# A change to a kernel

A Trainium2 kernel in raw Bass. Each change is traced through the code before it is run; then its result is given, and at the end why.

## The inputs

From the reference program:

~~~python
kernel_name = 'mk_recurrent_d2_jaxref_r8_273d60'
~~~

The reference program's inputs, by name, type and shape:

~~~text
L0_attn_x: float32 [2, 1024, 128]
L0_attn_w_qkv: float32 [128, 3072]
L0_attn_b_qkv: float32 [3072]
L0_attn_w_out: float32 [1024, 128]
L0_attn_b_out: float32 [128]
L0_ffn_router_w: float32 [128, 16]
L0_ffn_router_bias: float32 [16]
L0_ffn_expert_gate_w: float32 [15, 128, 64]
L0_ffn_expert_up_w: float32 [15, 128, 64]
L0_ffn_expert_down_w: float32 [15, 64, 128]
L0_ffn_conv_w: float32 [64, 128, 3]
L0_ffn_shared_up_w: float32 [128, 64]
L0_ffn_shared_down_w: float32 [64, 128]
L1_attn_gamma: float32 [128]
L1_attn_w_qkv: float32 [128, 3072]
L1_attn_w_out: float32 [1024, 128]
L1_ffn_w1_w: float32 [512, 128]
L1_ffn_w1_s: float32 [512]
L1_ffn_w2_w: float32 [512, 128]
L1_ffn_w2_s: float32 [512]
L1_ffn_h1_w: float32 [512, 512]
L1_ffn_h1_s: float32 [512]
L1_ffn_h2_w: float32 [512, 512]
L1_ffn_h2_s: float32 [512]
L1_ffn_w3_w: float32 [128, 512]
L1_ffn_w3_s: float32 [128]
~~~

## The kernel

This version passes the check below. Parts that the changes do not touch are left out, as marked.

~~~python
import math
from contextlib import ExitStack
import concourse.bass as bass
from concourse import mybir
F32 = mybir.dt.float32
F32R = mybir.dt.float32r
ACT = mybir.ActivationFunctionType
ALU = mybir.AluOpType
AX_X = mybir.AxisListType.X
P = 128
SEQS, LEN = 2, 1024
TOKENS = SEQS * LEN
CH = 512
CHUNKS = TOKENS // CH
HALVES = LEN // CH
HEADS, HD = 16, 64
PAIRS = HEADS // 2
STEPS = SEQS * PAIRS
KT = LEN // P
TT = CH // P
EXPERTS = 16
EPAIRS = EXPERTS // 2
HALO = 2
# ... lines 24 to 30 stand in the diff
RMS_EPS = 1e-12
SCALE = HD ** -0.5
CW = 128
LO = 32
KB = 1024
W_QK = 2 * P
W_V = W_QK + P
class Place:
    def __init__(self, nc, ctx, tag=""):
        self.nc, self.ctx, self.tag = nc, ctx, tag
    def sb(self, name, shape, dt=F32):
        return self.ctx.enter_context(self.nc.sbuf_tensor(self.tag + name, shape, dt))
    def ps(self, name, shape):
        return self.ctx.enter_context(self.nc.psum_tensor(self.tag + name, shape, F32))
    def sem(self, name):
        return self.ctx.enter_context(self.nc.semaphore(self.tag + name))
    def banks(self, *tiles):
        with ExitStack() as ctx:
            return [ctx.enter_context(self.nc.psum_tensor(n, shape, F32)) for n, shape in tiles]
class Region:
    def __init__(self, nc, start):
        self.nc, self.at = nc, -(-start // 32) * 32
    def sb(self, name, shape, dt=F32):
        t = self.nc.alloc_sbuf_tensor_at(name, shape, dt, offset=self.at)
        self.at += -(-4 * math.prod(shape[1:]) // 32) * 32
        return t
class Const:
    pass
def tile(t):
    return slice(t * P, t * P + P)
def first_norm(nc, c, a, x, xn, eps, weights_t, moe_w, sel, head_w, s_in, s_in2, s_head):
    with ExitStack() as ctx:
        at = Place(nc, ctx)
        SENT = 8
        ALL = TOKENS // P
# ... lines 66 to 70 left out
        top = at.sb("top", [P, ALL])
        sh = at.sb("sh", [P, ALL, EXPERTS])
        ex = at.sb("ex", [P, ALL, EXPERTS])
        sm = at.sb("sm", [P, ALL])
# ... lines 75 to 81 left out
        mask = at.sb("mask", [P, ALL, EXPERTS])
# ... lines 83 to 90 left out
        s_raw, s_l = at.sem("s_raw"), at.sem("s_l")
        s_fill, s_mean, s_cen, s_sq, s_var, s_sd, s_rs = (
            at.sem(n) for n in ("s_fill", "s_mean", "s_cen", "s_sq", "s_var", "s_sd", "s_rs"))
        s_spread, s_cur, s_logits, s_keep, s_lg, s_whi = (
            at.sem(n) for n in ("s_spread", "s_cur", "s_logits", "s_keep", "s_lg", "s_whi"))
        s_route, s_rex, s_turn, s_pad = (at.sem(n) for n in ("s_route", "s_rex", "s_turn", "s_pad"))
# ... lines 97 to 99 left out
        def quarter(t, i):
            size = t.shape[1] // CHUNKS
            return t[:, i * size:(i + 1) * size]
        def wide(v):
            return v[:, :].unsqueeze(2).to_broadcast([P, ALL, EXPERTS])
        with nc.Block() as block:
            @block.sync
            def _(sp):
                for i in range(2):
                    sp.dma_start(x[:, i, :], a["x"][:, i * CH:i * CH + CH]).then_inc(s_in, 16)
                sp.dma_start(c.ident[:, :], a["ident"]).then_inc(s_in, 16)
                for i in range(2, CHUNKS):
                    sp.dma_start(x[:, i, :], a["x"][:, i * CH:i * CH + CH]).then_inc(s_in2, 16)
                sp.dma_start(c.cols[:, :], a["cols"]).then_inc(s_in2, 16)
                sp.dma_start(rw[:, :], a["rw"]).then_inc(s_l, 16)
                sp.dma_start(rb[:, :, :], a["rb"].rearrange("p (t n) -> p t n", t=TT)).then_inc(s_l, 16)
# ... lines 116 to 123 stand in the diff
                pool.memset(eps[:, :], LN_EPS).then_inc(s_fill, 1)
                pool.memset(c.ones[:, :], 1.0)
                pool.memset(xn[:, 0, 0:HALO], 0.0)
                pool.memset(xn[:, HALVES, 0:HALO], 0.0)
                pool.memset(pr[:, :, EXPERTS:], -2.0)
                pool.memset(cm[:, :, EXPERTS + 1:LO], 0.0)
                pool.memset(cm[:, :, LO + EXPERTS:], 0.0)
                pool.memset(cm[:, :, EXPERTS:EXPERTS + 1], 1.0).then_inc(s_fill, 1)
                pool.wait_ge(s_raw, 16 * (len(raw) + 1))
                for i in range(CHUNKS):
                    pool.tensor_copy(quarter(sel, i), quarter(sel_raw, i))
                    for n, (hi, _) in moe_w.items():
# ... lines 136 to 143 left out
            def _(pe):
# ... lines 145 to 181 left out
            def _(act):
                act.wait_ge(s_fill, 1)
                for first in (0, 2):
                    both = (first, first + 1)
                    for i in both:
                        act.wait_ge(s_cen, i + 1)
                        act.activation(squares[i % 2][:, :], centred[i % 2][:, :], ACT.Square).then_inc(s_sq, 1)
                    for i in both:
                        act.wait_ge(s_var, i + 1)
                        act.activation(norm[i % 2][:, :], n_ps[i % 2][:, 0:TT], ACT.Sqrt, bias=eps[:, :]).then_inc(s_sd, 1)
                    for i in both:
                        act.wait_ge(s_cur, i + 1)
                        act.activation(xn[:, i, HALO:], cur[i % 2][:, :], ACT.Copy).then_inc(s_keep, 1)
                act.wait_ge(s_route, ROUTE["sh"])
                act.activation(ex[:, :, :], sh[:, :, :], ACT.Exp).then_inc(s_rex, 1)
            @block.vector
            def _(dve):
                for first in (0, 2):
# ... lines 200 to 204 left out
                    for i in both:
                        dve.wait_ge(s_sd, i + 1)
                        dve.reciprocal(inverse[i % 2][:, :], norm[i % 2][:, :]).then_inc(s_rs, 1)
# ... lines 208 to 220 left out
                dve.reduce_max(top[:, :], lg[:, :, :], AX_X).then_inc(s_route, 1)
                dve.wait_ge(s_route, ROUTE["sh0"])
                dve.tensor_tensor(sh[:, :, :], lg[:, :, :], wide(top), ALU.subtract).then_inc(s_route, 1)
                dve.wait_ge(s_rex, 1)
                dve.reduce_sum(sm[:, :], ex[:, :, :], AX_X).then_inc(s_route, 1)
                dve.wait_ge(s_route, ROUTE["sm"])
                dve.reciprocal(rsm[:, :], sm[:, :]).then_inc(s_route, 1)
                dve.wait_ge(s_route, ROUTE["rsm"])
                dve.tensor_tensor(pr[:, :, E], ex[:, :, :], wide(rsm), ALU.mult).then_inc(s_route, 1)
                dve.wait_ge(s_route, ROUTE["pr"])
                dve.sem_inc(s_pad, 1)
# ... lines 232 to 237 left out
                dve.sem_inc(s_pad, 1)
# ... lines 239 to 241 left out
                dve.reduce_sum(two[:, :], m8[:, :, 0:2], AX_X).then_inc(s_route, 1)
                dve.wait_ge(s_route, ROUTE["two"])
                dve.tensor_scalar(two_eps[:, :], two[:, :], 1e-6, None, ALU.add).then_inc(s_route, 1)
                dve.wait_ge(s_route, ROUTE["two_eps"])
                dve.reciprocal(rtwo[:, :], two_eps[:, :]).then_inc(s_route, 1)
                dve.tensor_scalar(mask[:, :, :], rep[:, :, E], 0.0, None, ALU.is_lt).then_inc(s_route, 1)
                dve.wait_ge(s_route, ROUTE["mask"])
                dve.tensor_tensor(wt[:, :, :], mask[:, :, :], pr[:, :, E], ALU.mult).then_inc(s_route, 1)
                dve.wait_ge(s_route, ROUTE["wt"])
                dve.tensor_tensor(cw[:, :, :], wt[:, :, :], wide(rtwo), ALU.mult).then_inc(s_route, 1)
                dve.wait_ge(s_route, ROUTE["cw"])
                dve.tensor_copy(cm[:, :, E].bitcast(F32R), cw[:, :, :]).then_inc(s_route, 1)
                dve.wait_ge(s_route, ROUTE["hi"])
                dve.tensor_tensor(cm[:, :, LO:LO + EXPERTS].bitcast(F32R), cw[:, :, :], cm[:, :, E], ALU.subtract)\
                   .then_inc(s_route, 1)
# ... lines 257 to 460 stand in the diff
    g_ps, u_ps, w_ps = ([t[:, :] for t in banks[2 * i:2 * i + 2]] for i in range(3))
    y_ps, n_ps = (t[:, :] for t in banks[6:])
    x_hi, x_lo = ([only.sb(f"xm_{part}{i}", [P, HALO + CH], F32R) for i in range(2)] for part in ("hi", "lo"))
    sg, su = ([only.sb(f"{n}{i}", [P, CH]) for i in range(2)] for n in ("sg", "su"))
    RING = 4
    h = [only.sb(f"h{i}", [P, CH]) for i in range(RING)]
    h_hi, h_lo = ([only.sb(f"h{i}{part}", [P, CH], F32R) for i in range(RING)] for part in ("hi", "lo"))
    gcol = keep.sb("gcol", [P, 1])
    own, gate, res, new = (keep.sb(n, [P, CH]) for n in ("own", "gate", "res", "new"))
    centred, squares, rsquares = (keep.sb(n, [P, CH]) for n in ("n1cen", "n1sq", "r1sq"))
    norm, inverse, rnorm, rclip, rinverse = (keep.sb(n, [P, TT]) for n in ("n1norm", "n1inv", "r1norm", "r1clip", "r1inv"))
    s_g, s_u, s_w, s_sg, s_su, s_h, s_hhi, s_hlo, s_y = (
        at.sem(n) for n in ("s_g", "s_u", "s_w", "s_sg", "s_su", "s_h", "s_hhi", "s_hlo", "s_y"))
    s_xhi, s_xlo, s_w8, s_own, s_sum, s_gate, s_gated, s_new = (
        at.sem(n) for n in ("s_xhi", "s_xlo", "s_w8", "s_own", "s_sum", "s_gate", "s_gated", "s_new"))
    s_mean, s_cen, s_sq, s_var, s_sd, s_rs, s_spread, s_xn = (
        at.sem(n) for n in ("s_mean", "s_cen", "s_sq", "s_var", "s_sd", "s_rs", "s_spread", "s_xn"))
    s_rsq, s_rvar, s_rsd, s_rclip, s_rrs, s_rspread, s_xr, s_xrhi, s_xrlo = (
        at.sem(n) for n in ("s_rsq", "s_rvar", "s_rsd", "s_rclip", "s_rrs", "s_rspread", "s_xr", "s_xrhi", "s_xrlo"))
    s_gcol = at.sem("s_gcol")
    ALL = CHUNKS * EPAIRS
# ... lines 482 to 519 left out
    def scalar_norm(act, kn, name):
        if name == "gate":
            act.wait_ge(s_sum, kn + 1)
# ... lines 523 to 526 left out
        elif name == "sd":
            act.wait_ge(s_var, kn + 1)
            act.activation(norm[:, :], n_ps[:, 0:TT], ACT.Sqrt, bias=eps[:, :]).then_inc(s_sd, 1)
        elif name == "rsq":
            act.wait_ge(s_xn, kn + 1)
            act.activation(rsquares[:, :], xn[:, kn, now], ACT.Square).then_inc(s_rsq, 1)
        elif name == "rsd":
            act.wait_ge(s_rvar, kn + 1)
            act.activation(rnorm[:, :], n_ps[:, 0:TT], ACT.Sqrt).then_inc(s_rsd, 1)
        elif name == "xr_hi":
            act.wait_ge(s_xr, kn + 1)
            act.activation(xr_hi[:, kn, :], xr[:, kn, :], ACT.Copy).then_inc(s_xrhi, 1)
    def vector_norm(dve, kn, name):
        if name == "sum":
            dve.wait_ge(s_y, (kn + 1) * EPAIRS)
            dve.wait_ge(s_own, kn + 1)
            dve.tensor_tensor(res[:, :], own[:, :], y_ps, ALU.add).then_inc(s_sum, 1)
        elif name == "gated":
            dve.wait_ge(s_gate, kn + 1)
            dve.scalar_tensor_tensor(out=new[:, :], in0=c.y[:, kn * CH:kn * CH + CH], scalar=c.cols[:, 0:1],
                                     in1=gate[:, :], op0=ALU.add, op1=ALU.mult).then_inc(s_gated, 1)
# ... lines 548 to 661 left out
    def gpsimd(pool, n):
        k, e = n // EPAIRS, n % EPAIRS
        t = n - 1
        if 0 <= t < ALL:
            r = t % RING
            if t >= RING:
                pool.wait_ge(s_y, t - RING + 1)
            pool.wait_ge(s_hhi, t + 1)
            pool.tensor_tensor(h_lo[r][:, :], h[r][:, :], h_hi[r][:, :].bitcast(F32), ALU.subtract).then_inc(s_hlo, 1)
        if e == 2 and k + 1 < CHUNKS:
            pool.wait_ge(s_xhi, k + 2)
            pool.tensor_tensor(x_lo[(k + 1) % 2][:, :], xn[:, k + 1, :], x_hi[(k + 1) % 2][:, :].bitcast(F32),
                               ALU.subtract).then_inc(s_xlo, 1)
# ... lines 675 to 677 left out
    s.s_y, s.s_sum, s.s_own, s.s_h, s.s_sg, s.s_su = s_y, s_sum, s_own, s_h, s_sg, s_su
    s.s_cen, s.s_sd, s.s_xn, s.s_rsd, s.s_xr, s.s_xrlo = s_cen, s_sd, s_xn, s_rsd, s_xr, s_xrlo
    return s
def second_attention(nc, c, e, a, xr, xr_hi, xr_lo, early, pairs, late, at):
    s = Const()
    w_raw = early.sb("w_raw", [P, PAIRS, W_V])
    wo = early.sb("wo", [P, PAIRS, P])
# ... lines 685 to 693 left out
    RING = 6
    prob = late.sb("prob", [P, RING, 2, CH])
    acc = late.sb("acc", [P, HALVES, 2, CH])
    o_sum, rden, o_n = (late.sb(n, [P, HALVES, CH]) for n in ("o_sum", "rden", "o_n"))
    st_ps, mx_ps, o_ps, pj_ps = at.banks(("st_ps", [P, 2, 2, CH]), ("mx_ps", [P, 2, CH]), ("o_ps", [P, CH]),
                                         ("pj_ps", [P, CH]))
    s_fill, s_rowfill, s_w, s_wo, s_whi, s_wlo = (
        at.sem(n) for n in ("s_fill", "s_rowfill", "s_w1", "s_wo", "s_whi1", "s_wlo"))
    s_pj, s_first = at.sem("s_pj"), at.sem("s_first")
# ... lines 703 to 705 left out
        at.sem(n) for n in ("s_hi", "s_lo", "s_v", "s_den", "s_osum", "s_rcp", "s_on", "s_out"))
# ... lines 707 to 741 left out
    def rows(h):
        return slice(HD * h, HD * h + HD)
# ... lines 744 to 778 left out
    def tensor_unit(pe, q, u):
# ... lines 780 to 789 left out
        if u[0] == "qk":
            _, t, half = u
# ... lines 792 to 840 left out
    def tensor_scores(pe, m, slot):
        half, j = slot // KT, slot % KT
        if j == 0:
            pe.wait_ge(s_max, 2 * m + half + 1)
        if m or slot >= 2:
            pe.wait_ge(s_exp, 16 * m + slot - 1)
        st = st_ps[:, slot % 2, :, :]
        qh, ql, kh, kl = (t[m % 2] for t in (q_hi, q_lo, k_hi, k_lo))
        for h in range(2):
            pe.matmul(st[:, h, :], kh[rows(h), tile(j)], qh[rows(h), half_of(half)], start=True, stop=False)
        for h in range(2):
            pe.matmul(st[:, h, :], kh[rows(h), tile(j)], ql[rows(h), half_of(half)], start=False, stop=False)
        for h in range(2):
            pe.matmul(st[:, h, :], kl[rows(h), tile(j)], qh[rows(h), half_of(half)], start=False, stop=False)
        for h in range(2):
            mm = pe.matmul(st[:, h, :], minus[rows(h), :], q_max[rows(h), half_of(half)], start=False, stop=True)
        mm.then_inc(s_st, 1)
    def tensor_outputs(pe, m, slot):
        half, j = slot // KT, slot % KT
# ... lines 860 to 890 left out
    def tensor(pe, m, b):
        first, second = maximum(m, b, 0), maximum(m, b, 1)
# ... lines 893 to 917 left out
    def scalar_unit(act, q, u):
        if u[0] == "qk":
            _, t, half = u
# ... lines 921 to 944 left out
    def scalar_begin(act):
        scalar_unit(act, 0, QK[0])
        scalar_unit(act, 0, QK[1])
        e.scalar(act, e.ALL)
        scalar_unit(act, 0, QK[2])
        scalar_unit(act, 0, QK[3])
        e.scalar_norm(act, LAST, "gate")
        act.wait_ge(e.s_y, e.ALL)
        scalar_unit(act, 0, ("v", 0))
        scalar_unit(act, 0, ("v", 1))
# ... lines 955 to 980 left out
    def vector_low(dve, q, u):
        _, t, half = u
# ... lines 983 to 986 left out
        half = u[1]
# ... lines 988 to 992 left out
        half = u[1]
# ... lines 994 to 1010 left out
    def vector_invert(dve, m, b, place):
        if (b, place) not in INVERT:
            return
        half, n, ahead = INVERT[b, place]
# ... lines 1015 to 1019 left out
        part = rden[:, half, tile(n)]
# ... lines 1021 to 1027 left out
    def vector_begin(dve):
        vector_low(dve, 0, QK[0])
        vector_low(dve, 0, QK[1])
        dve.wait_ge(s_rowfill, 2)
        vector_maxima(dve, 0, 0)
        vector_maxima(dve, 0, 1)
        vector_low(dve, 0, QK[2])
        vector_maxima(dve, 0, 2)
        vector_maxima(dve, 0, 3)
        e.vector_norm(dve, LAST, "sum")
        vector_low(dve, 0, QK[3])
        for n in range(4, 8):
            vector_maxima(dve, 0, n)
        dve.wait_ge(s_wo, 16 * (2 + PAIRS))
        vector_spread_max(dve, 0, ("tr", 0))
        vector_maxima(dve, 0, 8)
        vector_maxima(dve, 0, 9)
    def vector(dve, m, b):
        first, second = maximum(m, b, 0), maximum(m, b, 1)
# ... lines 1047 to 1070 left out
    def gpsimd(pool, m, slot):
        half, j = slot // KT, slot % KT
        if j == 0:
            return
        new, total = prob[:, (16 * m + slot) % RING, :, :], acc[:, half, :, :]
        if j == 1:
            old = prob[:, (16 * m + slot - 1) % RING, :, :]
            if m:
                pool.wait_ge(s_pj, count_of[m - 1, ("den", half)])
        else:
            old = total
            pool.wait_ge(s_acc, ADDS * m + 7 * half + j - 1)
        pool.wait_ge(s_exp, 16 * m + slot + 1)
        pool.tensor_tensor(total, old, new, ALU.add).then_inc(s_acc, 1)
    s.BATCHES = BATCHES
    s.sync, s.tensor, s.scalar, s.vector, s.gpsimd = sync, tensor, scalar, vector, gpsimd
    s.tensor_begin, s.scalar_begin, s.vector_begin = tensor_begin, scalar_begin, vector_begin
    s.vector_start, s.gpsimd_start = vector_start, gpsimd_start
    s.scalar_split, s.vector_split = scalar_split, vector_split
    s.s_pj, s.s_st, s.s_exp, s.s_mxr, s.s_pv, s.s_acc = s_pj, s_st, s_exp, s_mxr, s_pv, s_acc
# ... lines 1091 to 1094 left out
def last_network(nc, c, e, t2, a, x, xn, out, raw, at, token_places, weight_place, pair_place, raw_place, late_place):
# ... lines 1096 to 1102 left out
    RING = 3
# ... lines 1104 to 1109 left out
    BANKS = 7
    bank = at.banks(*((f"bank{i}", [P, CH]) for i in range(BANKS + 1)))
# ... lines 1112 to 1114 left out
    s_xhi, s_xlo, s_last, s_gate, s_mul, s_fin, s_store = (
        at.sem(n) for n in ("s_xhim", "s_xlom", "s_last", "s_gatem", "s_mul", "s_fin", "s_store"))
# ... lines 1117 to 1121 left out
    def use(k, layer, m, second=0):
# ... lines 1123 to 1146 left out
    def bank_free(pe, b, n):
# ... lines 1148 to 1155 left out
        k, layer, m, second = used((n - 1) * BANKS + b)
# ... lines 1157 to 1165 left out
        for second, w in ((0, "m1"), (1, "m2")):
# ... lines 1167 to 1294 left out
def experts_to_end(nc, c, a, x, xn, xr, xr_hi, xr_lo, eps, weights_t, moe_w, sel, out, XR, FIRST, HEAD):
    with ExitStack() as ctx:
        at = Place(nc, ctx)
        only = Region(nc, HEAD)
# ... lines 1299 to 1317 left out
        with nc.Block() as block:
            @block.sync
            def _(sp):
                t2.sync(sp)
                end.sync_raw(sp)
                end.sync_out(sp)
            @block.tensor
            def _(pe):
# ... lines 1326 to 1352 left out
            def _(act):
# ... lines 1354 to 1379 left out
            def _(dve):
# ... lines 1381 to 1413 left out
            def _(pool):
                t2.gpsimd_start(pool)
                for n in range(e.ALL + 1):
                    e.gpsimd(pool, n)
                for m in range(STEPS):
                    for slot in range(16):
                        t2.gpsimd(pool, m, slot)
                        if slot % 2 and split_at(m, slot // 2) is not None:
                            end.gpsimd_split(pool, split_at(m, slot // 2))
def two_layers(nc, a, out):
    with ExitStack() as ctx:
        at = Place(nc, ctx)
        c = Const()
        c.ident = at.sb("ident", [P, P])
# ... lines 1428 to 1430 left out
        c.cols = at.sb("cols", [P, 2 + 4 * HT + 1 + 1])
        x = at.sb("x", [P, CHUNKS, CH])
        xn = at.sb("xn", [P, CHUNKS, HALO + CH])
        eps = at.sb("eps", [P, 1])
        XR = nc.sbuf_base
        xr = at.sb("xr", [P, CHUNKS, CH])
        xr_hi, xr_lo = (at.sb(n, [P, CHUNKS, CH], F32R) for n in ("xr_hi", "xr_lo"))
        FIRST = nc.sbuf_base
        weights_t = at.sb("weights_t", [CW, CHUNKS, CH], F32R)
        moe_w = {n: [at.sb(f"{n}_{part}", [P, size], F32R) for part in ("hi", "lo")] for n, size in MOE_W.items()}
        sel = at.sb("sel", [CW, (EPAIRS + 1) * P], F32R)
        HEAD = nc.sbuf_base
# ... lines 1443 to 1452 stand in the diff
    import concourse.bacc as bacc
    from concourse.bass_utils import run_bass_kernel_spmd
    i = {k: np.asarray(v) for k, v in inputs.items()}
    f = np.float32
    a = {"x": i["L0_attn_x"].reshape(TOKENS, P).T}
    w = i["L0_attn_w_qkv"].reshape(P, HEADS, 3, HD)
    b = i["L0_attn_b_qkv"].reshape(HEADS, 3, HD)
    a["wq0"] = w[:, :, 0].reshape(P, -1)
    a["wkv0"] = w[:, :, 1:].reshape(P, -1)
    a["bq0"] = b[:, 0].reshape(PAIRS, P).T
    a["bkv0"] = b[:, 1:].reshape(HEADS, P).T
    a["wo0"] = i["L0_attn_w_out"].reshape(PAIRS, P, P).transpose(1, 0, 2).reshape(P, -1)
# ... lines 1465 to 1484 left out
    cols = [i["L0_attn_b_out"][:, None], i["L1_attn_gamma"][:, None]]
# ... lines 1486 to 1496 left out
    for e in range(EXPERTS):
        rows = [e, LO + e] if e < EXPERTS - 1 else [EXPERTS]
# ... lines 1499 to 1503 left out
    pos = np.zeros((LEN, HD), f)
# ... lines 1505 to 1507 left out
    tokens = np.arange(P) // HEADS
# ... lines 1509 to 1519 left out
~~~

## The check

Each version is built for the chip and then run in the instruction-level simulator with its race detector on. The run must end, and the outputs must be finite and agree with the reference within bounds. A version can fail by a data race, a semaphore race, a deadlock, NaN or inf, wrong values, a read of memory that it has not written, or a refusal by the build. The simulator fills memory that was never written with NaN and refuses most reads of bytes that still belong to an earlier tile.

## Change 1, to the kernel above

~~~diff
--- before.py
+++ after.py
@@ -24,7 +24,7 @@
 HID = 512
 HT = HID // P
 MOE_W = {"wg": EPAIRS * P, "wu": EPAIRS * P, "wd": EPAIRS * P, "wc": HALO * P}
-HEAD_W = {"wq0": PAIRS * P, "wkv0": HEADS * P, "wo0": PAIRS * P, "bq0": PAIRS, "bkv0": HEADS, "pos": LEN, "mask": P}
+HEAD_W = {"wo": (2, PAIRS, P), "bq": (2, PAIRS), "bk": (HEADS,), "bv": (HEADS,), "pos": (LEN,), "mask_h": (P,)}
 MLP_W = {"m1": (1, HID), "m2": (1, HID), "h1": (HT, HID), "h2": (HT, HID), "m3": (HT, P)}
 LOWEST = -3.0e38
 LN_EPS = 1e-5
@@ -116,8 +116,7 @@
                 for n, t in raw.items():
                     sp.dma_start(t[:, :], a[n]).then_inc(s_raw, 16)
                 sp.dma_start(sel_raw[:, :], a["sel"]).then_inc(s_raw, 16)
-                for n, t in head_w.items():
-                    sp.dma_start(t[:, :], a[n]).then_inc(s_head, 16)
+                load_head(sp, a, head_w, s_head)
             @block.gpsimd
             def _(pool):
                 pool.memset(c.mean[:, :], 1.0 / P)
@@ -257,204 +256,340 @@
                 for i in range(CHUNKS):
                     dve.wait_ge(s_turn, i + 1)
                     dve.tensor_copy(weights_t[:, i, :], t_ps[:, i * TT:i * TT + TT, :].rearrange("p t n -> p (t n)"))
-def head_attention(nc, c, a, xn, w, s_head):
+def load_head(sp, a, w, s_head):
+    sp.dma_start(w.wq[:, :, :], a["wq0"].rearrange("k (h n) -> k h n", n=HD)).then_inc(s_head, 16)
+    sp.dma_start(w.wkv[:, :, :], a["wkv0"].rearrange("k (h n) -> k h n", n=P)).then_inc(s_head, 16)
+    sp.dma_start(w.mask_h[:, :], a["mask"].rearrange("(t h) n -> h t n", h=HEADS)).then_inc(s_head, 16)
+    for s in range(SEQS):
+        rows = slice(HD * s, HD * s + HD)
+        sp.dma_start(w.bk[rows, :], a["bkv0"][0:HD, :]).then_inc(s_head, 16)
+        sp.dma_start(w.bv[rows, :], a["bkv0"][HD:P, :]).then_inc(s_head, 16)
+        sp.dma_start(w.pos[rows, :], a["pos"][0:HD, :]).then_inc(s_head, 16)
+        for odd in range(2):
+            of = slice(HD * odd, HD * odd + HD)
+            sp.dma_start(w.bq[rows, odd, :], a["bq0"][of, :]).then_inc(s_head, 16)
+            sp.dma_start(w.wo[rows, odd, :, :], a["wo0"][of, :].rearrange("d (p n) -> d p n", n=P)).then_inc(s_head, 16)
+HEAD_LOADS = 3 + 3 * SEQS + 4 * SEQS
+def head_attention(nc, c, xn, w, s_head, at):
+    s = Const()
     BLK = 128
-    BLOCKS = TOKENS // BLK
-    GROUPS = 4
-    G = 8
-    PER_BLOCK = BLK // (GROUPS * G)
-    TURNS = BLOCKS * PER_BLOCK
-    with ExitStack() as ctx:
-        at = Place(nc, ctx, "ha_")
-        wq, wkv, wo = (w[n][:, :].rearrange("k (h n) -> k h n", n=P) for n in ("wq0", "wkv0", "wo0"))
-        bq, bkv, mask, pos = w["bq0"], w["bkv0"], w["mask"], w["pos"]
-        q = [at.sb(f"q{i}", [P, BLK * HEADS]) for i in range(2)]
-        kv = [at.sb(f"kv{i}", [P, BLK * HEADS]) for i in range(2)]
-        masked = [at.sb(f"masked{i}", [P, GROUPS, P]) for i in range(2)]
-        top = [at.sb(f"top{i}", [P, GROUPS]) for i in range(2)]
-        shift = [at.sb(f"shift{i}", [P, GROUPS]) for i in range(2)]
-        total = [at.sb(f"total{i}", [P, GROUPS]) for i in range(4)]
-        rtotal = [at.sb(f"rtotal{i}", [P, GROUPS]) for i in range(4)]
-        ex = [at.sb(f"ex{i}", [P, GROUPS, P]) for i in range(4)]
-        prob = [at.sb(f"prob{i}", [P, GROUPS, P]) for i in range(4)]
-        prob_t = [at.sb(f"prob_t{i}", [P, GROUPS, P]) for i in range(2)]
-        v_t = [at.sb(f"v_t{i}", [P, GROUPS, HD]) for i in range(4)]
-        o = [at.sb(f"o{i}", [P, PAIRS, BLK]) for i in range(2)]
-        pj_ps = [at.ps(f"pj_ps{i}", [P, 4, BLK]) for i in range(2)]
-        s_ps = [at.ps(f"s_ps{i}", [P, GROUPS, P]) for i in range(2)]
-        v_ps, p_ps = at.ps("v_ps", [P, GROUPS, P]), at.ps("p_ps", [P, GROUPS, P])
-        o_ps, y_ps = at.ps("o_ps", [P, GROUPS, G * PAIRS]), at.ps("y_ps", [P, BLK])
-        s_pj, s_pjout = at.sem("s_pj"), at.sem("s_pjout")
-        s_score, s_vturn, s_top, s_shift, s_ex, s_vt = (
-            at.sem(n) for n in ("s_score", "s_vturn", "s_top", "s_shift", "s_ex", "s_vt"))
-        s_rt, s_norm, s_pturn, s_pt, s_o, s_oc = (at.sem(n) for n in ("s_rt", "s_norm", "s_pturn", "s_pt", "s_o", "s_oc"))
-        s_y, s_yc = at.sem("s_y"), at.sem("s_yc")
-        s_zero, s_pad = at.sem("s_zero"), at.sem("s_pad")
-        UNITS = 6
-        UNIT_AT = {0: (0, 1), 1: (2, 3), 2: (4, 5)}
-        def x_of(b):
-            return xn[:, b // TT, HALO + (b % TT) * BLK:HALO + (b % TT + 1) * BLK]
-        def pos_of(b):
-            return pos[:, (b % (LEN // BLK)) * BLK:(b % (LEN // BLK) + 1) * BLK]
-        def group(n, g):
-            t = n % PER_BLOCK
-            return tile(t * GROUPS + g)
-        def units(n):
-            b = n // PER_BLOCK + 1
-            return [(b, u) for u in UNIT_AT.get(n % PER_BLOCK, ())] if b < BLOCKS else []
-        with nc.Block() as block:
-            @block.tensor
-            def _(pe):
-                def project(b, u):
-                    n = b * UNITS + u
-                    if n >= 2:
-                        pe.wait_ge(s_pjout, n - 1)
-                    for j in range(4):
-                        lhs = wq[:, 4 * u + j, :] if u < 2 else wkv[:, 4 * (u - 2) + j, :]
-                        mm = pe.matmul(pj_ps[n % 2][:, j, :], lhs, x_of(b), start=True, stop=True)
-                    mm.then_inc(s_pj, 1)
-                pe.wait_ge(s_head, 16 * len(w))
-                for u in range(UNITS):
-                    project(0, u)
-                for n in range(TURNS + 4):
-                    b = n // PER_BLOCK
-                    if n < TURNS:
-                        if n % PER_BLOCK == 0:
-                            if n == 0:
-                                pe.wait_ge(s_zero, 1)
-                            pe.wait_ge(s_pjout, (b + 1) * UNITS)
-                        if n >= 2:
-                            pe.wait_ge(s_top, n - 1)
-                        for g in range(GROUPS):
-                            mm = pe.matmul(s_ps[n % 2][:, g, :], q[b % 2][:, group(n, g)], kv[b % 2][:, group(n, g)],
-                                           start=True, stop=True)
-                        mm.then_inc(s_score, 1)
-                        if n >= 1:
-                            pe.wait_ge(s_vt, n)
-                        for g in range(GROUPS):
-                            mm = pe.transpose(v_ps[:, g, :], kv[b % 2][:, group(n, g)], c.ident[:, :])
-                        mm.then_inc(s_vturn, 1)
-                    for b_next, u in units(n):
-                        project(b_next, u)
-                    t = n - 2
-                    if 0 <= t < TURNS:
-                        pe.wait_ge(s_norm, t + 1)
-                        if t >= 1:
-                            pe.wait_ge(s_pt, t)
-                        for g in range(GROUPS):
-                            mm = pe.transpose(p_ps[:, g, :], prob[t % 4][:, g, :], c.ident[:, :])
-                        mm.then_inc(s_pturn, 1)
-                    t = n - 3
-                    if 0 <= t < TURNS:
-                        pe.wait_ge(s_vt, t + 1)
-                        pe.wait_ge(s_pt, t + 1)
-                        if t >= 1:
-                            pe.wait_ge(s_oc, t)
-                        for g in range(GROUPS):
-                            for odd in range(2):
-                                mm = pe.matmul(o_ps[HD * odd:HD * odd + HD, g, :], v_t[t % 4][:, g, :],
-                                               prob_t[t % 2][:, g, odd:P:2], start=True, stop=True, skip_group_check=True)
-                        mm.then_inc(s_o, 1)
-                    if n % PER_BLOCK == PER_BLOCK - 1 and n >= PER_BLOCK:
-                        b = n // PER_BLOCK - 1
-                        pe.wait_ge(s_oc, (b + 1) * PER_BLOCK)
-                        if b >= 1:
-                            pe.wait_ge(s_yc, b)
-                        for p in range(PAIRS):
-                            mm = pe.matmul(y_ps[:, :], wo[:, p, :], o[b % 2][:, p, :], start=p == 0, stop=p == PAIRS - 1)
-                        mm.then_inc(s_y, 1)
-            @block.vector
-            def _(dve):
-                def project(b, u):
-                    n = b * UNITS + u
-                    if u == 0 and b >= 2:
-                        dve.wait_ge(s_score, (b - 1) * PER_BLOCK)
-                        dve.wait_ge(s_vturn, (b - 1) * PER_BLOCK)
-                    dve.wait_ge(s_pj, n + 1)
-                    if u < 2:
-                        q_out = q[b % 2][0:HD, :].rearrange("r (t h) -> r h t", h=HEADS)
-                        for odd in range(2):
-                            rows = slice(HD * odd, HD * odd + HD)
-                            d = dve.tensor_tensor(q_out[:, 8 * u + odd:8 * u + 8:2, :], pj_ps[n % 2][rows, :, :],
-                                                  bq[rows, 4 * u:4 * u + 4].unsqueeze(2).to_broadcast([HD, 4, BLK]),
-                                                  ALU.add)
-                    else:
-                        kv_out = kv[b % 2][:, :].rearrange("r (t h) -> r h t", h=HEADS)
-                        for j in range(4):
-                            h = 4 * (u - 2) + j
-                            d = dve.scalar_tensor_tensor(out=kv_out[:, h, :], in0=pj_ps[n % 2][:, j, :],
-                                                         scalar=bkv[:, h:h + 1], in1=pos_of(b), op0=ALU.add, op1=ALU.add)
-                    d.then_inc(s_pjout, 1)
-                for i in range(2):
-                    d = dve.memset(q[i][HD:P, :], 0.0)
-                d.then_inc(s_zero, 1)
-                dve.wait_ge(s_head, 16 * len(w))
-                for u in range(UNITS):
-                    project(0, u)
-                for n in range(TURNS + 4):
-                    if n < TURNS:
-                        if n >= 2:
-                            dve.wait_ge(s_ex, n - 1)
-                        dve.wait_ge(s_score, n + 1)
-                        dve.sem_inc(s_pad, 1)
-                        for g in range(GROUPS):
-                            d = dve.tensor_tensor_reduce(masked[n % 2][:, g, :], s_ps[n % 2][:, g, :], mask[:, :], 1.0,
-                                                         LOWEST, ALU.add, ALU.max, top[n % 2][:, g:g + 1])
-                        d.then_inc(s_top, 1)
-                        dve.wait_ge(s_top, n + 1)
-                        dve.tensor_scalar(shift[n % 2][:, :], top[n % 2][:, :], -SCALE, None, ALU.mult).then_inc(s_shift, 1)
-                    for b_next, u in units(n):
-                        project(b_next, u)
-                    t = n - 1
-                    if 0 <= t < TURNS:
-                        if t >= 4:
-                            dve.wait_ge(s_norm, t - 3)
-                        dve.wait_ge(s_ex, t + 1)
-                        dve.reciprocal(rtotal[t % 4][:, :], total[t % 4][:, :]).then_inc(s_rt, 1)
-                    t = n - 3
-                    if 0 <= t < TURNS:
-                        b, part = t // PER_BLOCK, t % PER_BLOCK
-                        if part == 0 and b >= 2:
-                            dve.wait_ge(s_y, b - 1)
-                        dve.wait_ge(s_o, t + 1)
-                        tokens = slice(part * GROUPS * G, (part + 1) * GROUPS * G)
-                        dve.tensor_copy(o[b % 2][:, :, tokens].rearrange("r p t -> r t p"),
-                                        o_ps[:, :, :].rearrange("r g (t p) -> r (g t) p", p=PAIRS)).then_inc(s_oc, 1)
-            @block.scalar
-            def _(act):
-                for n in range(TURNS + 4):
-                    if n < TURNS:
-                        if n >= 4:
-                            act.wait_ge(s_norm, n - 3)
-                        act.wait_ge(s_shift, n + 1)
-                        for g in range(GROUPS):
-                            d = act.activation(ex[n % 4][:, g, :], masked[n % 2][:, g, :], ACT.Exp,
-                                               bias=shift[n % 2][:, g:g + 1], scale=SCALE,
-                                               accum_out=total[n % 4][:, g:g + 1])
-                        d.then_inc(s_ex, 1)
-                        if n >= 4:
-                            act.wait_ge(s_o, n - 3)
-                        act.wait_ge(s_vturn, n + 1)
-                        act.activation(v_t[n % 4][:, :, :], v_ps[:, :, HD:P], ACT.Copy).then_inc(s_vt, 1)
-                    t = n - 2
-                    if 0 <= t < TURNS:
-                        if t >= 2:
-                            act.wait_ge(s_o, t - 1)
-                        act.wait_ge(s_pturn, t + 1)
-                        act.activation(prob_t[t % 2][:, :, :], p_ps[:, :, :], ACT.Copy).then_inc(s_pt, 1)
-                    if n % PER_BLOCK == PER_BLOCK - 1 and n >= PER_BLOCK:
-                        b = n // PER_BLOCK - 1
-                        act.wait_ge(s_y, b + 1)
-                        act.activation(c.y[:, b * BLK:b * BLK + BLK], y_ps[:, :], ACT.Copy).then_inc(s_yc, 1)
-            @block.gpsimd
-            def _(pool):
-                for t in range(TURNS):
-                    if t >= 4:
-                        pool.wait_ge(s_pturn, t - 3)
-                    pool.wait_ge(s_rt, t + 1)
-                    pool.tensor_tensor(prob[t % 4][:, :, :], ex[t % 4][:, :, :],
-                                       rtotal[t % 4][:, :].unsqueeze(2).to_broadcast([P, GROUPS, P]), ALU.mult)\
-                        .then_inc(s_norm, 1)
+    BLOCKS = LEN // BLK
+    GROUPS, G = 8, 8
+    TURN = GROUPS * G
+    TURNS = LEN // TURN
+    UNIT = 4
+    QU = HEADS // UNIT
+    UNITS = 3 * QU
+    s.TURNS = TURNS
+    q, k = ([at.sb(f"{n}{i}", [P, HEADS, BLK]) for i in range(2)] for n in ("q", "k"))
+    v = [at.sb(f"v{i}", [P, BLK // TURN, G, HEADS, GROUPS]) for i in range(2)]
+    kb = at.sb("kb", [P, HEADS, BLK])
+    same = at.sb("same", [P, HEADS, G])
+    own = at.sb("own", [P, GROUPS])
+    sm = [at.sb(f"sm{i}", [P, SEQS * GROUPS // 2, HEADS, G]) for i in range(2)]
+    sc, ex, prob = ([at.sb(f"{n}{i}", [P, SEQS, HEADS, GROUPS]) for i in range(2)] for n in ("sc", "ex", "prob"))
+    top, total, rtotal = ([at.sb(f"{n}{i}", [P, SEQS, GROUPS]) for i in range(2)] for n in ("top", "total", "rtotal"))
+    pt = [at.sb(f"pt{i}", [P, SEQS, HEADS, G]) for i in range(2)]
+    wide0 = at.sb("wide0", [P, SEQS, G // 2, HEADS, GROUPS])
+    wide1 = [at.sb(f"wide1{i}", [P, SEQS, G // 2, HEADS, GROUPS]) for i in range(2)]
+    vt = [at.sb(f"vt{i}", [P, G, P]) for i in range(3)]
+    o = at.sb("o", [P, G, HEADS, GROUPS])
+    s_ps = at.ps("s_ps", [P, SEQS, CH])
+    x_ps = at.ps("x_ps", [P, SEQS, CH])
+    o_ps = [at.ps(f"o_ps{i}", [P, G // 2, P]) for i in range(2)]
+    pj_ps = [at.ps(f"pj_ps{i}", [P, UNIT, BLK]) for i in range(2)]
+    PT, Y, VT = slice(0, P), slice(P, P + TURN), slice(P + TURN, 3 * P + TURN)
+    s_mask = at.sem("s_mask")
+    s_pj, s_qk, s_vo, s_kb = (at.sem(n) for n in ("s_pj", "s_qk", "s_vo", "s_kb"))
+    s_score, s_mul, s_red, s_vt, s_vtc, s_wide, s_o, s_oc = (
+        at.sem(n) for n in ("s_score", "s_mul", "s_red", "s_vt", "s_vtc", "s_wide", "s_o", "s_oc"))
+    s_top, s_sub, s_ex, s_sum, s_rec, s_prob, s_pt, s_ptc, s_y, s_yc = (
+        at.sem(n) for n in ("s_top", "s_sub", "s_ex", "s_sum", "s_rec", "s_prob", "s_pt", "s_ptc", "s_y", "s_yc"))
+    def rows(seq):
+        return slice(HD * seq, HD * seq + HD)
+    def group(t, i, g):
+        return t.rearrange("r h n -> r (h n)")[:, i % 2 * GROUPS + g::2 * GROUPS]
+    def by_group(t):
+        return t[:, :, :, :].rearrange("r s h g -> r s g h")
+    def over_heads(t):
+        return t[:, :, :].unsqueeze(2).to_broadcast([P, SEQS, HEADS, GROUPS])
+    def units(i, of):
+        b = i // 2 + 1
+        return [(b, i % 2 * UNITS // 2 + u) for u in of] if i < TURNS and b < BLOCKS else []
+    def wide_of(n, r):
+        return wide1[n % 2] if r else wide0
+    def tensor_project(pe, b, u):
+        n = b * UNITS + u
+        if n >= 2:
+            b_was, u_was = divmod(n - 2, UNITS)
+            if u_was < 2 * QU:
+                pe.wait_ge(s_qk, b_was * 2 * QU + u_was + 1)
+            else:
+                pe.wait_ge(s_vo, b_was * QU + u_was - 2 * QU + 1)
+        for j in range(UNIT):
+            h = u % QU * UNIT + j
+            if u < QU:
+                lhs = w.wq[:, h % PAIRS * 2 + h // PAIRS, :]
+            elif u < 2 * QU:
+                lhs = w.wkv[:, h, 0:HD]
+            else:
+                lhs = w.wkv[:, h, HD:P]
+            for seq in range(SEQS):
+                at_token = HALO + b % TT * BLK
+                mm = pe.matmul(pj_ps[n % 2][rows(seq), j, :], lhs,
+                               xn[:, seq * HALVES + b // TT, at_token:at_token + BLK],
+                               start=True, stop=True, skip_group_check=True)
+        mm.then_inc(s_pj, 1)
+    def tensor_scores(pe, i, half):
+        if half == 0 and i % 2 == 0:
+            pe.wait_ge(s_qk, (i // 2 + 1) * 2 * QU)
+        if 2 * i + half >= 1:
+            pe.wait_ge(s_mul, 2 * i + half)
+        for g in range(GROUPS // 2):
+            for seq in range(SEQS):
+                mm = pe.matmul(s_ps[:, seq, tile(g)],
+                               group(q[i // 2 % 2][rows(seq)], i, half * GROUPS // 2 + g),
+                               group(k[i // 2 % 2][rows(seq)], i, half * GROUPS // 2 + g),
+                               start=True, stop=True)
+        mm.then_inc(s_score, 1)
+    def tensor_values(pe, i, half):
+        if half == 0 and i % 2 == 0:
+            pe.wait_ge(s_vo, (i // 2 + 1) * QU)
+        if 2 * i + half >= 1:
+            pe.wait_ge(s_vtc, 2 * i + half)
+        for t in range(G // 2):
+            cols = slice(VT.start + t % 2 * P, VT.start + t % 2 * P + P)
+            mm = pe.transpose(x_ps[:, t // 2, cols], v[i // 2 % 2][:, i % 2, half * G // 2 + t, :, :], c.ident[:, :])
+        mm.then_inc(s_vt, 1)
+    def tensor_turn(pe, n):
+        pe.wait_ge(s_prob, n + 1)
+        if n >= 1:
+            pe.wait_ge(s_ptc, n)
+        for seq in range(SEQS):
+            mm = pe.transpose(x_ps[:, seq, PT], prob[n % 2][:, seq, :, :], c.ident[:, :])
+        mm.then_inc(s_pt, 1)
+    def tensor_out(pe, n, r):
+        pe.wait_ge(s_vtc, 2 * n + r + 1)
+        pe.wait_ge(s_wide, 2 * n + r + 1)
+        if n >= 1:
+            pe.wait_ge(s_oc, 2 * (n - 1) + r + 1)
+        for t in range(G // 2):
+            for seq in range(SEQS):
+                mm = pe.matmul(o_ps[r][rows(seq), t, :], vt[n % 3][:, r * G // 2 + t, rows(seq)],
+                               wide_of(n, r)[:, seq, t, :, :], start=True, stop=True, skip_group_check=True)
+        mm.then_inc(s_o, 1)
+    def tensor_y(pe, n):
+        pe.wait_ge(s_oc, 2 * n + 2)
+        if n >= 1:
+            pe.wait_ge(s_yc, n)
+        for h in range(HEADS):
+            for seq in range(SEQS):
+                mm = pe.matmul(x_ps[:, seq, Y], w.wo[rows(seq), h // PAIRS, h % PAIRS, :], o[rows(seq), :, h, :],
+                               start=h == 0, stop=h == HEADS - 1, skip_group_check=True)
+        mm.then_inc(s_y, 1)
+    def tensor_begin(pe):
+        pe.wait_ge(s_head, 16 * HEAD_LOADS)
+        for u in range(UNITS):
+            tensor_project(pe, 0, u)
+    def tensor(pe, i):
+        if i < TURNS:
+            tensor_scores(pe, i, 0)
+        for b, u in units(i, (0, 1)):
+            tensor_project(pe, b, u)
+        if 0 <= i - 3:
+            tensor_out(pe, i - 3, 1)
+        for b, u in units(i, (2,)):
+            tensor_project(pe, b, u)
+        if i < TURNS:
+            tensor_values(pe, i, 0)
+            tensor_scores(pe, i, 1)
+        if 0 <= i - 3:
+            tensor_y(pe, i - 3)
+        for b, u in units(i, (3, 4)):
+            tensor_project(pe, b, u)
+        if 0 <= i - 2 < TURNS:
+            tensor_out(pe, i - 2, 0)
+        for b, u in units(i, (5,)):
+            tensor_project(pe, b, u)
+        if 0 <= i - 1 < TURNS:
+            tensor_turn(pe, i - 1)
+        if i < TURNS:
+            tensor_values(pe, i, 1)
+    def vector_project(dve, b, u):
+        n = b * UNITS + u
+        if u >= 2 * QU:
+            return
+        if u == 0 and b >= 2:
+            dve.wait_ge(s_score, 4 * (b - 1))
+        heads = slice(u % QU * UNIT, u % QU * UNIT + UNIT)
+        if u < QU:
+            dve.wait_ge(s_pj, n + 1)
+            bias = w.bq[:, :, :].rearrange("r o p -> r (o p)")[:, heads].unsqueeze(2).to_broadcast([P, UNIT, BLK])
+            d = dve.tensor_tensor(q[b % 2][:, heads, :], pj_ps[n % 2][:, :, :], bias, ALU.add)
+        else:
+            dve.wait_ge(s_kb, b * QU + u - QU + 1)
+            dve.wait_ge(s_pj, n + 1)
+            d = dve.tensor_tensor(k[b % 2][:, heads, :], pj_ps[n % 2][:, :, :], kb[:, heads, :], ALU.add)
+        d.then_inc(s_qk, 1)
+    def vector_same(dve, i, half):
+        dve.wait_ge(s_score, 2 * i + half + 1)
+        dve.tensor_tensor(sm[half][:, :, :, :], s_ps[:, :, :].rearrange("r s (g h t) -> r (s g) h t", g=GROUPS // 2, t=G),
+                          same[:, :, :].unsqueeze(1).to_broadcast([P, SEQS * GROUPS // 2, HEADS, G]), ALU.mult)\
+           .then_inc(s_mul, 1)
+    def vector_reduce(dve, i, half):
+        dve.wait_ge(s_mul, 2 * i + half + 1)
+        if i >= 2:
+            dve.wait_ge(s_sub, i - 1)
+        of = slice(half * GROUPS // 2, half * GROUPS // 2 + GROUPS // 2)
+        dve.reduce_sum(by_group(sc[i % 2])[:, :, of, :],
+                       sm[half][:, :, :, :].rearrange("r (s g) h t -> r s g h t", s=SEQS), AX_X).then_inc(s_red, 1)
+    def vector_begin(dve):
+        dve.wait_ge(s_head, 16 * HEAD_LOADS)
+        dve.tensor_scalar(same[:, :, :], w.mask_h[:, :].rearrange("r (t h) -> r h t", h=HEADS), 0.0, None, ALU.is_ge)
+        dve.tensor_scalar(own[:, :], w.mask_h[:, 0:P:HEADS], 0.0, None, ALU.is_ge).then_inc(s_mask, 1)
+        for u in range(UNITS):
+            vector_project(dve, 0, u)
+        dve.wait_ge(s_mask, 1)
+    def vector(dve, i):
+        if i < TURNS:
+            vector_same(dve, i, 0)
+        for b, u in units(i, (0,)):
+            vector_project(dve, b, u)
+        n = i - 1
+        if 0 <= n < TURNS:
+            dve.wait_ge(s_ex, n + 1)
+            dve.reduce_sum(total[n % 2][:, :, :], by_group(ex[n % 2]), AX_X).then_inc(s_sum, 1)
+        if i < TURNS:
+            vector_reduce(dve, i, 0)
+        if 0 <= n < TURNS:
+            dve.wait_ge(s_sum, n + 1)
+            dve.reciprocal(rtotal[n % 2][:, :, :], total[n % 2][:, :, :]).then_inc(s_rec, 1)
+        for b, u in units(i, (1, 2)):
+            vector_project(dve, b, u)
+        if i < TURNS:
+            vector_same(dve, i, 1)
+        for b, u in units(i, (3,)):
+            vector_project(dve, b, u)
+        if i < TURNS:
+            vector_reduce(dve, i, 1)
+        for b, u in units(i, (4,)):
+            vector_project(dve, b, u)
+        if i < TURNS:
+            dve.wait_ge(s_red, 2 * i + 2)
+            dve.reduce_max(top[i % 2][:, :, :], by_group(sc[i % 2]), AX_X).then_inc(s_top, 1)
+        for b, u in units(i, (5,)):
+            vector_project(dve, b, u)
+    def scalar_project(act, b, u):
+        n = b * UNITS + u
+        if u < 2 * QU:
+            return
+        if u == 2 * QU and b >= 2:
+            act.wait_ge(s_vt, 4 * (b - 1))
+        act.wait_ge(s_pj, n + 1)
+        for j in range(UNIT):
+            h = u % QU * UNIT + j
+            d = act.activation(v[b % 2][:, :, :, h, :].rearrange("r o t g -> r t o g"),
+                               pj_ps[n % 2][:, j, :].rearrange("r (t o g) -> r t o g", t=G, g=GROUPS),
+                               ACT.Identity, bias=w.bv[:, h:h + 1])
+        d.then_inc(s_vo, 1)
+    def scalar_out(act, n, r):
+        if r == 0 and n >= 1:
+            act.wait_ge(s_y, n)
+        act.wait_ge(s_o, 2 * n + r + 1)
+        act.activation(o[:, r * G // 2:r * G // 2 + G // 2, :, :], o_ps[r][:, :, :].rearrange("r t (h g) -> r t h g", g=GROUPS),
+                       ACT.Copy).then_inc(s_oc, 1)
+    def scalar_values(act, i, half):
+        if i >= 3:
+            act.wait_ge(s_o, 2 * (i - 3) + half + 1)
+        act.wait_ge(s_vt, 2 * i + half + 1)
+        act.activation(vt[i % 3][:, half * G // 2:half * G // 2 + G // 2, :].rearrange("r (s t) n -> r s (t n)", s=2),
+                       x_ps[:, :, VT], ACT.Copy).then_inc(s_vtc, 1)
+    def scalar_begin(act):
+        act.wait_ge(s_head, 16 * HEAD_LOADS)
+        for u in range(UNITS):
+            scalar_project(act, 0, u)
+    def scalar(act, i):
+        n = i - 1
+        if 0 <= n < TURNS:
+            act.wait_ge(s_sub, n + 1)
+            act.activation(ex[n % 2][:, :, :, :], ex[n % 2][:, :, :, :], ACT.Exp, scale=SCALE).then_inc(s_ex, 1)
+        for b, u in units(i, (0, 1)):
+            scalar_project(act, b, u)
+        if 0 <= i - 3:
+            scalar_out(act, i - 3, 1)
+        for b, u in units(i, (2,)):
+            scalar_project(act, b, u)
+        if i < TURNS:
+            scalar_values(act, i, 0)
+        if 0 <= i - 3:
+            n = i - 3
+            act.wait_ge(s_y, n + 1)
+            tokens = c.y[:, :].rearrange("r (s b t o g) -> r s b t o g", s=SEQS, t=G, g=GROUPS, o=BLK // TURN)
+            act.activation(tokens[:, :, n // 2, :, n % 2, :], x_ps[:, :, Y].rearrange("r s (t g) -> r s t g", t=G),
+                           ACT.Copy).then_inc(s_yc, 1)
+        for b, u in units(i, (3, 4)):
+            scalar_project(act, b, u)
+        if 0 <= i - 2 < TURNS:
+            scalar_out(act, i - 2, 0)
+        for b, u in units(i, (5,)):
+            scalar_project(act, b, u)
+        n = i - 1
+        if 0 <= n < TURNS:
+            if n >= 2:
+                act.wait_ge(s_wide, 2 * (n - 1))
+            act.wait_ge(s_pt, n + 1)
+            act.activation(pt[n % 2][:, :, :, :].rearrange("r s h t -> r s (h t)"), x_ps[:, :, PT], ACT.Copy)\
+               .then_inc(s_ptc, 1)
+        if i < TURNS:
+            scalar_values(act, i, 1)
+    def gpsimd_keys(pool, b, j):
+        if b >= 1:
+            pool.wait_ge(s_qk, (b - 1) * 2 * QU + QU + j + 1)
+        heads = slice(j * UNIT, j * UNIT + UNIT)
+        pool.tensor_tensor(kb[:, heads, :], w.pos[:, b * BLK:b * BLK + BLK].unsqueeze(1).to_broadcast([P, UNIT, BLK]),
+                           w.bk[:, heads].unsqueeze(2).to_broadcast([P, UNIT, BLK]), ALU.add).then_inc(s_kb, 1)
+    def gpsimd_wide(pool, n, r):
+        pool.wait_ge(s_ptc, n + 1)
+        if n >= 2 - (r == 0):
+            pool.wait_ge(s_o, 2 * (n - 1) + 1 if r == 0 else 2 * (n - 2) + 2)
+        for seq in range(SEQS):
+            t = pt[n % 2][:, seq, :, r * G // 2:r * G // 2 + G // 2].rearrange("r h t -> r t h")
+            d = pool.tensor_tensor(wide_of(n, r)[:, seq, :, :, :].rearrange("r t h g -> r t h g"),
+                                   t.unsqueeze(3).to_broadcast([P, G // 2, HEADS, GROUPS]),
+                                   own[:, :].unsqueeze(1).unsqueeze(1).to_broadcast([P, G // 2, HEADS, GROUPS]), ALU.mult)
+        d.then_inc(s_wide, 1)
+    def gpsimd_begin(pool):
+        pool.wait_ge(s_head, 16 * HEAD_LOADS)
+        for j in range(QU):
+            gpsimd_keys(pool, 0, j)
+        for j in range(2):
+            gpsimd_keys(pool, 1, j)
+        pool.wait_ge(s_mask, 1)
+    def gpsimd(pool, i):
+        n = i - 1
+        if 0 <= n < TURNS:
+            pool.wait_ge(s_top, n + 1)
+            pool.tensor_tensor(ex[n % 2][:, :, :, :], sc[n % 2][:, :, :, :], over_heads(top[n % 2]), ALU.subtract)\
+                .then_inc(s_sub, 1)
+        if 0 <= i - 2 < TURNS:
+            gpsimd_wide(pool, i - 2, 0)
+        if 0 <= n < TURNS:
+            if n >= 2:
+                pool.wait_ge(s_pt, n - 1)
+            pool.wait_ge(s_rec, n + 1)
+            pool.tensor_tensor(prob[n % 2][:, :, :, :], ex[n % 2][:, :, :, :], over_heads(rtotal[n % 2]), ALU.mult)\
+                .then_inc(s_prob, 1)
+        if 0 <= i - 2 < TURNS:
+            gpsimd_wide(pool, i - 2, 1)
+        b = i // 2 + 1 + i % 2
+        if i < TURNS and b < BLOCKS:
+            for j in ((0, 1) if i % 2 else (2, 3)):
+                gpsimd_keys(pool, b, j)
+    s.tensor_begin, s.tensor = tensor_begin, tensor
+    s.vector_begin, s.vector = vector_begin, vector
+    s.scalar_begin, s.scalar = scalar_begin, scalar
+    s.gpsimd_begin, s.gpsimd = gpsimd_begin, gpsimd
+    return s
 def experts(nc, c, x, xn, xr, xr_hi, xr_lo, eps, weights_t, moe_w, sel, at, only, keep):
     s = Const()
     banks = at.banks(*((n, [P, CH]) for n in ("g_ps0", "g_ps1", "u_ps0", "u_ps1", "w_ps0", "w_ps1", "y_ps", "n_ps")))
@@ -1443,10 +1578,36 @@
         s_in, s_in2 = at.sem("s_in"), at.sem("s_in2")
         with ExitStack() as first:
             one = Place(nc, first)
-            head_w = {n: one.sb("head_" + n, [P, size]) for n, size in HEAD_W.items()}
+            room = Region(nc, XR)
+            head_w = Const()
+            head_w.wq, head_w.wkv = room.sb("head_wq", [P, HEADS, HD]), room.sb("head_wkv", [P, HEADS, P])
+            head_w.wo, head_w.bq, head_w.bk, head_w.bv, head_w.pos, head_w.mask_h = (
+                one.sb("head_" + n, [P, *size]) for n, size in HEAD_W.items())
             s_head = one.sem("s_head")
             first_norm(nc, c, a, x, xn, eps, weights_t, moe_w, sel, head_w, s_in, s_in2, s_head)
-            head_attention(nc, c, a, xn, head_w, s_head)
+            with ExitStack() as second:
+                head = head_attention(nc, c, xn, head_w, s_head, Place(nc, second, "ha_"))
+                with nc.Block() as block:
+                    @block.tensor
+                    def _(pe):
+                        head.tensor_begin(pe)
+                        for i in range(head.TURNS + 3):
+                            head.tensor(pe, i)
+                    @block.scalar
+                    def _(act):
+                        head.scalar_begin(act)
+                        for i in range(head.TURNS + 3):
+                            head.scalar(act, i)
+                    @block.vector
+                    def _(dve):
+                        head.vector_begin(dve)
+                        for i in range(head.TURNS + 3):
+                            head.vector(dve, i)
+                    @block.gpsimd
+                    def _(pool):
+                        head.gpsimd_begin(pool)
+                        for i in range(head.TURNS + 3):
+                            head.gpsimd(pool, i)
         experts_to_end(nc, c, a, x, xn, xr, xr_hi, xr_lo, eps, weights_t, moe_w, sel, out, XR, FIRST, HEAD)
 def kernel(**inputs):
     import numpy as np
~~~

### Trace

1. The hunks in order.
   - `HEAD_W` gets new keys and tuple shapes.
   - The sync loop becomes `load_head`, which increments `s_head`.
   - `head_attention` is rewritten. PSUM becomes `s_ps` (2 banks), `x_ps` (2 banks, split by column into `PT`, `Y`, `VT`), `o_ps` (2) and `pj_ps` (2). There are new SBUF rings and about 23 semaphores.
   - `two_layers` puts `head_wq`/`head_wkv` in a `Region` at `XR` and runs the four engines in a block for `TURNS + 3` = 19 trips.

2. Do the load counts agree? There are three loads outside the loop. Each of the two `s` trips has three more plus two for each of two `odd` values, so 7 × 2 = 14, and 17 in all. `HEAD_LOADS = 3 + 3 * SEQS + 4 * SEQS` is 17. Only the full total is waited for, so shared counting on one semaphore is harmless. The mask load pairs a [16, 8, 128] source with a [128, 128] destination; element counts and order agree, and whether the builder insists on equal ranks is not visible.

3. Do the bytes fit? `head_wq` is 4096 and `head_wkv` 8192, so 12288 from `XR`, inside the 24576 bytes of `xr`, `xr_hi`, `xr_lo`.
   - Visible persistent tiles come to about 90.3 KB: `weights_t` 8192, `moe_w` 26624, `sel` 4608, the `xr` family 24576, `x` 8192, `xn` 8224, with `c.y` taken as 8192 and the small constants.
   - Head weights add 12992.
   - The `ha_` tiles are `q`/`k` 32768, `v` 16384, `kb` 8192, `sm` 8192, `sc`/`ex`/`prob` 6144, `pt` 2048, `wide0`+`wide1` 12288, `vt` 12288, `o` 4096 and small ones 928, so 103328.
   
   The sum is near 206.6 KB against about 212,800 bytes. Lines 1428 to 1430 are left out, so the total is not exact, but nothing shown overflows.

4. Are the values right? Query head slot h reads `w.wq[:, h % PAIRS * 2 + h // PAIRS, :]`, so slot odd·8+pair is original head 2·pair+odd, matching the removed `8 * u + odd` writes. `bq` flattened as `(o p)` and `wo` indexed `[h // PAIRS, h % PAIRS]` use the same order. `group` picks columns h·128 + t·16 + o·8 + g, 128 of them ordered (h t). `same` keeps matching t, and the reduce over t leaves `sc` as (h, g). After the transpose the partitions are (h, g), and `own` is compared on g. The algebra closes.

5. Does the key ring stall? `gpsimd_begin` makes b=0 j 0–3 and b=1 j 0–1, so `s_kb` reaches 6. At i=0 DVE project (1,4) needs 5 and (1,5) needs 6. Pool trip 0 makes j 2, 3, waiting `s_qk` 7 and 8. DVE (1,6) at i=1 needs 7, which is available. Pool trip 1 waits `s_qk` 13, given by DVE (1,4). The last trip with keys is i=12, b=7. No cycle here.

6. Are the SBUF rings ordered?
   - `q`/`k` of block b≥2 wait `s_score` 4(b−1), exactly block b−2's last half.
   - `sc` waits `s_sub` i−1.
   - `prob` waits `s_pt` n−1, and `pt` waits `s_wide` 2(n−1).
   - `wide0` waits `s_o` 2(n−1)+1, and `wide1` waits 2(n−2)+2.
   - `vt` waits `s_o` of turn i−3, and `o` waits `s_y` n.

   At i=5 each producer lies on an earlier trip or earlier in the same trip of its engine, so these hold.

7. Are the operands legal? GpSimd touches only SBUF. `vector_same` multiplies one PSUM input by one SBUF input. Score outputs use row groups 0 and 64, but seq chooses a different bank of `s_ps`. `o_ps` uses column tiles of one bank with full K. `tensor_y` uses different row tiles into different banks. Those match the Trainium skill's PSUM page on row and column tiles.

8. Are the single-purpose banks ordered? `tensor_scores` waits `s_mul` 2i+half before rewriting `s_ps`. `pj_ps[n % 2]` waits for the consumer of n−2. `o_ps[r]` waits `s_oc` 2(n−1)+r+1. All close by bank.

9. `x_ps` has shape [P, 2, 512], so seq 0 and seq 1 are one bank each, and every bank holds `PT` columns 0–127, `Y` 128–191 and `VT` 192–447. PE writes and ACT reads all three. Are they ordered by bank, or only by columns? On PE trip i=1 the tail is `tensor_turn(pe, 0)`, whose last transpose increments `s_pt` to 1, then `tensor_values(pe, 1, 1)`. The latter waits only `pe.wait_ge(s_vtc, 2 * i + half)`, that is `s_vtc` ≥ 3.

10. On ACT trip 1 the order is `scalar_values(act, 1, 0)`, raising `s_vtc` to 3, then `act.wait_ge(s_pt, n + 1)` and the read of `x_ps[:, :, PT]`, incrementing `s_ptc`. Only afterwards comes `scalar_values(act, 1, 1)`. So `s_vtc` 3 is reached before the `PT` read. Once `s_pt` is 1, ACT reads both banks while PE transposes into `VT` of both banks. The next PE wait on `s_ptc` is in `tensor_turn(pe, 1)`, a trip later. Nothing orders the pair.

11. Does any indirect wait save it? `tensor_values(pe, 1, 1)` has no other wait, and it follows the turn directly. The same shape appears at i=3: after `tensor_values(pe, 3, 0)`, `tensor_y(pe, 0)` waits `s_oc` ≥ 2, which ACT raises before `scalar_values(act, 3, 0)`. The `Y` matmuls may then run against the `VT` read. `tensor_scores(pe, 3, 1)` between them waits `s_mul` 7, a DVE count.

12. Is disjointness of columns enough? The Trainium skill's PSUM page says the collision goes by bank and quadrant: a TensorE write against a ScalarE read at other columns of the bank still raises the error, and the read mostly returns wrong data. All 128 partitions are involved on both sides, so no quadrant separation helps.

13. Weighing: counts, layout, space and rings close on the printed lines. The open access is the `PT` copy against the `VT` transposes from trip 1 on, likely on any schedule since both start from the same transposes. The forecast is a PSUM bank conflict in `x_ps`, reported as a race. The remaining doubts are whether the detector judges by bank or by bytes, and the mask load's unequal ranks.

Verdict before the run: it fails with a data race (chance of passing: 36 in 100).

### Result

The version failed with a data race.

~~~text
PsumBankConflict: PSUM bank conflict (core 0): Activation READ(ha_x_ps) and the earlier PE WRITE(ha_x_ps) both use PSUM bank 2, partitions 0-31, and nothing orders them: the earlier instruction is PE instruction #308 and engine Activation is only synchronized with PE instructions through #306.
Prior Instruction I-660 :  PE Matmult out=[dt.float32@ha_x_ps_set+320:[[1024, 128], [1, 128]]] in=[dt.float32@ident_set:[[128, 128], [1, 128]], dt.float32@ha_v0_set+1664:[[2048, 128], [1, 128]]] start_tensor_calc=True stop_tensor_calc=True is_transpose=True tile_size=(128, 128) tile_position=(0, 0) 
Current Instruction I-2722 : ACT Activation wait:S[ha_s_pt]>=1 out=[dt.float32@ha_pt0_set:[[256, 128], [1, 256]]] in=[dt.float32@ha_x_ps_set:[[1024, 128], [512, 2], [1, 128]], 0, 1, 0] func=ActivationFunctionType.Copy  update:S[ha_s_ptc]++1
~~~

## Trying a fix

Steps 9 to 12 found this fault: PE #308 is a VT transpose at column 320, while ACT's PT read waits only for `ha_s_pt` 1, through #306, in bank 2. Step 11's Y case is the same slip. Every x_ps write must await ACT's preceding read.

~~~diff
--- before.py
+++ after.py
@@ -354,4 +354,6 @@
         mm.then_inc(s_score, 1)
     def tensor_values(pe, i, half):
+        if half == 1 and i >= 1:
+            pe.wait_ge(s_ptc, i)
         if half == 0 and i % 2 == 0:
             pe.wait_ge(s_vo, (i // 2 + 1) * QU)
@@ -363,4 +365,8 @@
         mm.then_inc(s_vt, 1)
     def tensor_turn(pe, n):
+        if n >= 2:
+            pe.wait_ge(s_yc, n - 1)
+        else:
+            pe.wait_ge(s_vtc, 2 * n + 3)
         pe.wait_ge(s_prob, n + 1)
         if n >= 1:
@@ -380,4 +386,6 @@
         mm.then_inc(s_o, 1)
     def tensor_y(pe, n):
+        pe.wait_ge(s_vtc, min(2 * n + 7, 2 * TURNS))
+        pe.wait_ge(s_ptc, min(n + 2, TURNS))
         pe.wait_ge(s_oc, 2 * n + 2)
         if n >= 1:
~~~

PE and ACT visit `x_ps` in the same order: first values, `Y`, `PT`, second values. Each write now awaits the preceding read, including the tail, where the caps are 32 and 16. Each awaited read needs only PE work issued earlier, and the projections and rings add no cycle, so a deadlock is unlikely. The remaining risk is a later fault that the early stop hid, in values or in another ring; the printed counts show none. Chance of passing: 85 in 100.

The patched version passed the check.

The run confirms that the check passes with the added waits; the patched version was not run on a chip. The patch cures the fault: all three column ranges remain, and the values, `Y` and `PT` accesses alternate by bank. It gives up the overlap between PE writes and ACT reads in `x_ps`, which the shared banks rule out. The `tensor_y` waits were not tested alone. In `tensor_y`, the `s_ptc` wait adds no order at any n: the `s_oc` wait there already asks for `scalar_out(act, n, 1)`, which ACT issues after the `PT` read that the `s_ptc` wait counts.

## Why change 1 failed

The deciding rule is on the Trainium skill's PSUM page and in the message: order goes by bank and quadrant, not by columns. Before the change the value and probability turns had a whole bank each, `v_ps` and `p_ps`, so the waits on `s_vt` and `s_pt` were enough. By that page a chip would be harmed when the accesses overlap: `PSUM_COLLISION`, with reads mostly wrong. This kernel on a chip: not run.

The trace in hindsight. Steps 9 to 12 decided it, and they hold. Step 3 rested partly on left-out lines, and step 2 left the mask load's ranks open; the build accepted both, since the simulator ran. Step 13's doubt about bank or bytes is settled: the detector goes by bank. The second fault, step 11's `tensor_y(pe, 0)` against the `VT` read, is real by the same waits though not reported. The patched version closes it with the `s_vtc` wait in `tensor_y`, which asks for 7 at n = 0, the count that `scalar_values(act, 3, 0)` raises. No step names a third pair: nothing ordered the transposes of `tensor_turn(pe, 1)` after the `VT` read of `scalar_values(act, 2, 0)`. The `s_vtc` wait in `tensor_turn`, 5 at n = 1, closes that one.

To carry over. When a rewrite packs several PSUM results into one bank by columns, check for every access that its waits, direct or through other engines, cover each other engine's last access anywhere in the same bank and 32-partition quadrant, not only of the same columns.
